# A change to a kernel

A Trainium2 kernel in raw Bass. Each change is traced through the code before it is run; then its result is given, and at the end why.

## The inputs

From the reference program:

~~~python
kernel_name = 'mk_conv_seq_d4_conv_nchw512_r4_b485a4'
~~~

The reference program's inputs, by name, type and shape:

~~~text
x: float32 [2, 128, 16, 16]
L0_conv_gamma: float32 [128]
L0_conv_beta: float32 [128]
L0_conv_wq: float32 [128, 128]
L0_conv_bq: float32 [128]
L0_conv_wk: float32 [128, 128]
L0_conv_bk: float32 [128]
L0_conv_wv: float32 [128, 128]
L0_conv_bv: float32 [128]
L0_conv_wp: float32 [128, 128]
L0_conv_bp: float32 [128]
L1_conv_Wq: float32 [16, 128]
L1_conv_bq: float32 [16]
L1_conv_Wk: float32 [16, 128]
L1_conv_bk: float32 [16]
L1_conv_Wv: float32 [128, 128]
L1_conv_bv: float32 [128]
L1_conv_gamma_pam: float32 [1]
L1_conv_gamma_cam: float32 [1]
L2_conv_Wq: float32 [192, 128]
L2_conv_Wk: float32 [192, 128]
L2_conv_Wv: float32 [128, 128]
L2_conv_Wout: float32 [128, 128]
L2_conv_bout: float32 [128]
L3_conv_norm_g: float32 [128, 1, 1]
L3_conv_q_w: float32 [128, 128]
L3_conv_q_dw: float32 [128, 1, 3, 3]
L3_conv_k_w: float32 [128, 128]
L3_conv_k_dw: float32 [128, 1, 3, 3]
L3_conv_v_w: float32 [128, 128]
L3_conv_v_dw: float32 [128, 1, 3, 3]
L3_conv_out_w: float32 [128, 128]
L3_conv_out_norm_g: float32 [128, 1, 1]
L3_conv_ff_g1: float32 [128, 1, 1]
L3_conv_ff_w1: float32 [256, 128]
L3_conv_ff_g2: float32 [256, 1, 1]
L3_conv_ff_w2: float32 [128, 256]
~~~

## The kernel

This version passes the check below. Parts that the changes do not touch are left out, as marked.

~~~python
import concourse.bass as bass
from concourse import mybir
from contextlib import ExitStack
NB = 2
C = 128
H = W = 16
N = H * W
NT = N // 128
CQ = C // 8
HEADS, D = 8, 16
QUAD = 32
HG = C // QUAD
# ... lines 13 to 15 left out
TAPS = 9
# ... lines 17 to 29 left out
PACK_C = [("w1x1T", 3 * C), ("cmean", C), ("headmask", C), ("outwT", C), ("w1T", HID), ("w2T", HID), ("kdw", TAPS), ("vdw", TAPS)]
# ... lines 31 to 36 left out
def build(nc, x, pack_a, pack_b, pack_c, taps, out):
# ... lines 38 to 41 left out
    with ExitStack() as ctx:
# ... lines 43 to 59 left out
        tapw = sb("tapw", [128, TAPS * C])
        convw = sb("convw", [128, TAPS, C])
# ... lines 62 to 121 left out
        vprod = [p2[n // NT][:, n % NT, :].rearrange("p (h w) -> p h w", h=H) for n in range(TAPS - 1)]
# ... lines 123 to 149 left out
        NAMES = """a2_in warm_set vec a_in x_in b_in c_in tap_in zeroed mhalf_set wg_done conv_w wpv_p wpv_w bias0_w gbv_w outw_c w1g_w w1c_w
# ... lines 151 to 154 left out
            x3_d x3T_p ve3_d rs3_d mean3_p xc3_d rb3_p f_d k3m_d ek_d ekT_p ekT_d v3_d qs_d eq_d qn_d qT_p qT_d
# ... lines 156 to 185 left out
        def _(pool):
# ... lines 187 to 206 left out
            for t in range(TAPS):
# ... lines 208 to 219 left out
            def v_sums(first, last):
                def stage(b):
                    for n in range(first, last):
                        (oy, ox), (iy, ix) = shifted(*CENTRE_FIRST[n])
                        pool.wait_ge(s["vprod_d"], TAPS * b + n + 1)
                        if n > 1:
                            pool.wait_ge(s["vsum_d"], (TAPS - 1) * b + n - 1)
# ... lines 227 to 231 left out
            for stage, b in ((rs2_widen, 0), (root3, 0), (v_sums(1, 6), 0), (root3, 1), (v_sums(6, TAPS), 0), (v_sums(1, TAPS), 1),
# ... lines 233 to 235 left out
        def _(act):
# ... lines 237 to 302 left out
            def rb2_evac(b):
                act.wait_ge(s["rb2_p"], b + 1)
                nc.scalar.activation(rb2[b][:, :], LA[b][:, 0:N], ACT.Copy).then_inc(s["rb2_d"], 1)
            def rs2_widen(b):
                act.wait_ge(s["rs2_d"], b + 1)
                nc.scalar.activation(rsx2[b][:, :, :, :], rsum2[b][:, :, :].unsqueeze(3).broadcast_to([128, NT, HEADS, D]),
                                     ACT.Copy).then_inc(s["rsx2_d"], 1)
            def shift_edges(b):
                act.wait_ge(s["f_d"], b + 1)
                act.wait_ge(s["zeroed"], 3 * NB)
                nc.scalar.activation(fsh[0][b][:, 1:H + 1, 1:W], fsh[1][b][:, 1:H + 1, 0:W - 1], ACT.Copy).then_inc(s["f0_d"], 1)
                nc.scalar.activation(fsh[2][b][:, 1:H + 1, 0:W - 1], fsh[1][b][:, 1:H + 1, 1:W], ACT.Copy).then_inc(s["f2_d"], 1)
            def v_products(first, last):
                def stage(b):
                    act.wait_ge(s["v1x1_p"], b + 1)
                    act.wait_ge(s["t2_p"], STEPS)
                    for n in range(first, last):
                        if b and n:
                            act.wait_ge(s["vsum_d"], n)
                        dst = vprod[n - 1] if n else vacc[b][:, :, :]
                        nc.scalar.activation(dst, LC[b][:, 0:N].rearrange("p (h w) -> p h w", h=H), ACT.Copy,
                                             scale=tap("vdw", *CENTRE_FIRST[n])).then_inc(s["vprod_d"], 1)
                return stage
            def q_exp(b):
                act.wait_ge(s["qs_d"], b + 1)
                nc.scalar.activation(eq[b][:, :, :, :], qs[b][:, :, :, :], ACT.Exp).then_inc(s["eq_d"], 1)
            def k_exp(b):
                act.wait_ge(s["k3m_d"], b + 1)
                nc.scalar.activation(ek[b][:, :], kc[b][:, :], ACT.Exp, bias=nmk[b][:, :],
                                     accum_out=sumk[b][:, :]).then_inc(s["ek_d"], 1)
            def ekT_evac(b):
                act.wait_ge(s["ekT_p"], b + 1)
                nc.scalar.activation(ekT[b][:, :, :], tiles(LB[b], 4)[:, 0:NT, :], ACT.Copy).then_inc(s["ekT_d"], 1)
            def v3_evac(b):
                act.wait_ge(s["v3_p"], b + 1)
                nc.scalar.activation(v3[b][:, :, :], tiles(LD[b], 4)[:, 0:NT, :], ACT.Copy).then_inc(s["v3_d"], 1)
            def qT_evac(b):
                act.wait_ge(s["qT_p"], b + 1)
                nc.scalar.activation(qT[b][:, :], LB[b][:, 0:N], ACT.Copy).then_inc(s["qT_d"], 1)
            def o3_tanh(b):
                act.wait_ge(s["o3_p"], b + 1)
                nc.scalar.activation(th[b][:, :], LA[b][:, 0:N], ACT.Tanh, scale=0.5).then_inc(s["th_d"], 1)
            def yc_evac(b):
                act.wait_ge(s["yc_p"], b + 1)
                nc.scalar.activation(ycg[b][:, :], LC[b][:, 0:N], ACT.Copy, scale=A("out_norm_g")).then_inc(s["ycg_d"], 1)
            def gelu_table(b):
                act.wait_ge(s["mhalf_set"], 1)
                nc.scalar.activation(gelu_first[:, :], mhalf[:, 0:1], ACT.Gelu).then_inc(s["table_set"], 1)
            def gelu(b):
                act.wait_ge(s["rs5_d"], b + 1)
                act.wait_ge(s["h_p"], b + 1)
                for t in range(NT):
                    nc.scalar.activation(h3[b][:, t, :], tiles(LD[b])[:, t, :], ACT.Gelu,
                                         scale=rs3[b][:, 2, t:t + 1]).then_inc(s["h_d"], 1)
            def hT_evac(b):
                act.wait_ge(s["hT_p"], b + 1)
                nc.scalar.activation(hT3[b][:, :, :], tiles(LC[b]), ACT.Copy).then_inc(s["hT_d"], 1)
            def rb6_evac(b):
                act.wait_ge(s["rb6_p"], b + 1)
                nc.scalar.activation(rb4[b][:, :], LB[b][:, 0:N], ACT.Copy).then_inc(s["rb6_d"], 1)
            def first_parts(b):
                act.wait_ge(s["q2_d"], NB)
                act.wait_ge(s["k2_d"], NB)
                for n, src in enumerate((q2[1], k2[1])):
                    nc.scalar.activation(parts2[n][:, 0, :], src[:, :], ACT.Copy).then_inc(s["part_d"], 1)
            def second_parts(b):
                for n in range(2):
                    act.wait_ge(s["rest_d"], n + 1)
                    nc.scalar.activation(parts2[n][:, 1, :], rest2[n][:, :], ACT.Copy).then_inc(s["part_d"], 1)
            between = {11: rb2_evac, 17: shift_edges}
            v2_evac(0)
            first_parts(1)
            second_parts(1)
            for u in range(STEPS + LAG):
                if u >= LAG and (u - LAG) % 2:
                    head_evac(u - LAG)
                if u < STEPS:
                    head_exps(u)
                if u == 0:
                    v2_evac(1)
# ... lines 383 to 390 stand in the diff
        def _(dve):
            counts = {}
            def vec_done(name):
                counts.setdefault(name, []).append(sum(len(c) for c in counts.values()) + 1)
            def vec_at(name, nth):
                return counts[name][nth - 1]
            def vec_last(name):
                return counts[name][-1]
            def norm_stats(b, n, src, ready, ve_d, count):
                for t in range(NT):
                    dve.wait_ge(ready, count(t))
                    nc.vector.bn_stats(st3[b][:, n, t, :], src(t)).then_inc(s["vec"], 1)
                    vec_done("st")
                dve.wait_ge(s["vec"], vec_last("st"))
                for t in range(NT):
                    nc.vector.bn_aggr(mv3[b][:, n, t, :], st3[b][:, n, t, :]).then_inc(s["vec"], 1)
                    vec_done("mv")
                dve.wait_ge(s["vec"], vec_last("mv"))
                nc.vector.tensor_scalar_add(ve3[b][:, n, :], mv3[b][:, n, :, 1], EPS_LN).then_inc(ve_d, 1)
            def row_max(b, scores, ready, nm, max_d):
                dve.wait_ge(ready, b + 1)
                nc.vector.tensor_reduce(nm, tiles(scores), AX.X, ALU.max, negate=True).then_inc(max_d, 1)
            nc.vector.memset(warm[:, :], 0.0).then_inc(s["warm_set"], 1)
            for b in range(NB):
                dve.wait_ge(s["x_in"], 32)
                nc.vector.bn_stats(st0[b][:, :], x0[b][:, :]).then_inc(s["vec"], 1)
                vec_done("st0")
            for b in range(NB):
                dve.wait_ge(s["vec"], vec_at("st0", b + 1))
                nc.vector.bn_aggr(mv0[:, b, :], st0[b][:, :]).then_inc(s["vec"], 1)
                vec_done("mv0")
            for b in range(NB):
                dve.wait_ge(s["vec"], vec_at("mv0", b + 1))
                nc.vector.scalar_tensor_tensor(mv0[:, b, 1:2], mv0[:, b, 0:1], mv0[:, b, 0:1], mv0[:, b, 1:2],
                                               ALU.mult, ALU.add).then_inc(s["gin0_d"], 1)
            dve.wait_ge(s["g0_p"], 1)
            nc.vector.tensor_copy(gs0[:, :, :].rearrange("p b m -> p (b m)"), bank[0][:, 0:2 * NB]).then_inc(s["vec"], 1)
            vec_done("g0")
            dve.wait_ge(s["vec"], vec_at("g0", 1))
            nc.vector.scalar_tensor_tensor(nm0[:, :], gs0[:, :, 0], -1.0, gs0[:, :, 0], ALU.mult, ALU.mult).then_inc(s["vec"], 1)
            vec_done("nm0")
            dve.wait_ge(s["vec"], vec_at("nm0", 1))
            nc.vector.scalar_tensor_tensor(ve0[:, :], gs0[:, :, 1], EPS_GN, nm0[:, :], ALU.add, ALU.add).then_inc(s["ve0_d"], 1)
            dve.wait_ge(s["rstd0_d"], 1)
            nc.vector.tensor_scalar_mul(a0[:, :], rstd0[:, :], A("gamma")).then_inc(s["vec"], 1)
            vec_done("a0")
            dve.wait_ge(s["vec"], vec_at("a0", 1))
            nc.vector.tensor_mul(ma0[:, :], a0[:, :], gs0[:, :, 0]).then_inc(s["vec"], 1)
            vec_done("ma0")
            dve.wait_ge(s["vec"], vec_at("ma0", 1))
            nc.vector.tensor_scalar(nb0[:, :], ma0[:, :], A("beta"), None, ALU.subtract).then_inc(s["vec"], 1)
            vec_done("b0")
            dve.wait_ge(s["vec"], vec_at("b0", 1))
            for b in range(NB):
                nc.vector.tensor_scalar(hn0[b][:, :], x0[b][:, :], a0[:, b:b + 1], nb0[:, b:b + 1],
                                        ALU.mult, ALU.subtract).then_inc(s["hn0_d"], 1)
            dve.wait_ge(s["wpv_p"], 1)
            nc.vector.tensor_copy(wpvT[:, :], bank[3][:, 0:C]).then_inc(s["wpv_w"], 1)
            nc.vector.tensor_add(bias0[:, :], bank[3][:, C:C + 1], A("bp0")).then_inc(s["bias0_w"], 1)
            def q0_evac(b):
                dve.wait_ge(s["q0_p"], b + 1)
                nc.vector.tensor_scalar(q0[b][:, :], bank[4 * b][:, 0:N], A("bq0"), float(C) ** -0.5,
                                        ALU.add, ALU.mult).then_inc(s["q0_d"], 1)
            def xb0_sum(b):
                dve.wait_ge(s["bias0_w"], 1)
                nc.vector.tensor_scalar_add(xb0[b][:, :], x0[b][:, :], bias0[:, :]).then_inc(s["vec"], 1)
                vec_done("xb0")
            def max0(b):
                row_max(b, bank[4 * b + 3], s["s0_p"], nmax[b][:, 0:NT], s["max0_d"])
            def sums0(b):
                dve.wait_ge(s["e0_d"], NT * (b + 1))
                nc.vector.reciprocal(rsum0[b][:, :], psum_[b][:, 0:NT]).then_inc(s["rs0_d"], 1)
            def p0T_evac(b):
                dve.wait_ge(s["t0_p"], b + 1)
                nc.vector.tensor_copy(pT0[b][:, :, :], tiles(bank[4 * b])).then_inc(s["pT0_d"], 1)
            def centre_ff(b):
                dve.wait_ge(s["w2m_p"], 1)
                nc.vector.tensor_sub(w1c[:, :], w1g[:, :], bank[5][:, 0:HID]).then_inc(s["w1c_w"], 1)
                for j in range(2):
                    nc.vector.scalar_tensor_tensor(w2c[:, j, :], bank[5][:, HID:HID + C], -0.5, w2g[:, j, :],
# ... lines 471 to 580 left out
            def f_norm(b):
# ... lines 582 to 584 left out
                nc.vector.tensor_mul(fsh[1][b][:, 1:H + 1, :], xc3[b][:, :].rearrange("p (h w) -> p h w", h=H),
                                     LA[b][:, 0:N].rearrange("p (h w) -> p h w", h=H)).then_inc(s["f_d"], 1)
            def k_taps(b, first=0, last=TAPS):
                dve.wait_ge(s["k1x1_p"], b + 1)
                k1x1 = LB[b][:, 0:N].rearrange("p (h w) -> p h w", h=H)
                for n in range(first, last):
# ... lines 591 to 594 left out
                    if n >= 2:
                        dve.wait_ge(s["vec"], vec_at("ktap", TAPS * b + n - 1))
# ... lines 597 to 602 left out
                if last < TAPS:
                    return
                dve.wait_ge(s["vec"], vec_at("ktap", TAPS * (b + 1)))
# ... lines 606 to 610 left out
            def k_taps_0(b):
                k_taps(b, 0, 3)
            def k_taps_3(b):
                k_taps(b, 3, 6)
            def k_taps_6(b):
                k_taps(b, 6, 8)
            def k_taps_8(b):
                k_taps(b, 8, TAPS)
            def heads(t, b):
                return t[b][:, :, :].unsqueeze(3).broadcast_to([128, NT, HEADS, D])
            def q_max(b):
                dve.wait_ge(s["q3_p"], b + 1)
                q = tiles(LA[b], 4)[:, 0:NT, :].rearrange("p t (h d) -> p t h d", h=HEADS)
                nc.vector.tensor_reduce(mq[b][:, :, :], q, AX.X, ALU.max).then_inc(s["vec"], 1)
                vec_done("mq")
                dve.wait_ge(s["vec"], vec_at("mq", b + 1))
                nc.vector.tensor_tensor(qs[b][:, :, :, :], q, heads(mq, b), ALU.subtract).then_inc(s["qs_d"], 1)
            def q_norm(b):
                dve.wait_ge(s["eq_d"], b + 1)
                nc.vector.reduce_sum(sq[b][:, :, :], eq[b][:, :, :, :], AX.X).then_inc(s["vec"], 1)
                vec_done("sq")
                dve.wait_ge(s["vec"], vec_at("sq", b + 1))
                nc.vector.reciprocal(rq[b][:, :, :], sq[b][:, :, :]).then_inc(s["vec"], 1)
                vec_done("rq")
                dve.wait_ge(s["vec"], vec_at("rq", b + 1))
                nc.vector.tensor_tensor(qn[b][:, :, :, :], eq[b][:, :, :, :], heads(rq, b), ALU.mult).then_inc(s["qn_d"], 1)
            def k_sums(b):
                dve.wait_ge(s["ek_d"], b + 1)
                nc.vector.reciprocal(rsk[b][:, 0:1], sumk[b][:, :]).then_inc(s["vec"], 1)
                vec_done("rkr")
                dve.wait_ge(s["vec"], vec_at("rkr", b + 1))
                nc.vector.tensor_scalar(rsk[b][:, 1:2], rsk[b][:, 0:1], D ** -0.5, None, ALU.mult).then_inc(s["vec"], 1)
                vec_done("rk")
            def context(b):
                dve.wait_ge(s["ctx_p"], b + 1)
                dve.wait_ge(s["vec"], vec_at("rk", b + 1))
                nc.vector.scalar_tensor_tensor(cm[b][:, :], LC[b][:, 0:C], rsk[b][:, 1:2], K("headmask"),
                                               ALU.mult, ALU.mult).then_inc(s["cm_d"], 1)
            def silu(b):
                dve.wait_ge(s["th_d"], b + 1)
                nc.vector.scalar_tensor_tensor(s3[b][:, :], th[b][:, :], 1.0, LA[b][:, 0:N],
                                               ALU.add, ALU.mult).then_inc(s["s3_d"], 1)
            def y_stats(b):
                norm_stats(b, 1, lambda t: tiles(LD[b], 4)[:, t, :], s["yT_p"], s["ve4_d"], lambda t: b + 1)
            def x4_sum(b):
                dve.wait_ge(s["rb4_p"], b + 1)
                dve.wait_ge(s["ycg_d"], b + 1)
                nc.vector.tensor_mul(x4a[b][:, :], LB[b][:, 0:N], ycg[b][:, :]).then_inc(s["vec"], 1)
                vec_done("x4a")
                dve.wait_ge(s["vec"], vec_at("x4a", b + 1))
                nc.vector.tensor_add(x4[b][:, :], x4a[b][:, :], x3[b][:, :]).then_inc(s["x4_d"], 1)
            def x4_stats(b):
                norm_stats(b, 2, lambda t: tiles(LA[b], 4)[:, t, :], s["x4T_p"], s["ve5_d"], lambda t: b + 1)
            def h_stats(b):
                norm_stats(b, 3, lambda t: h3[b][:, t, :], s["h_d"], s["ve6_d"], lambda t: NT * b + t + 1)
            def y_sum(b):
                dve.wait_ge(s["ff_p"], b + 1)
                dve.wait_ge(s["rb6_d"], b + 1)
                nc.vector.tensor_mul(fo[b][:, :], LA[b][:, 0:N], rb4[b][:, :]).then_inc(s["vec"], 1)
                vec_done("fo")
                dve.wait_ge(s["vec"], vec_at("fo", b + 1))
                nc.vector.tensor_add(y[b][:, :], fo[b][:, :], x4[b][:, :]).then_inc(s["y_d"], 1)
            def rests(b):
                for n, src in enumerate((q2[1], k2[1])):
                    dve.wait_ge(s["part_d"], n + 1)
                    nc.vector.tensor_sub(rest2[n][:, :], src[:, :], parts2[n][:, 0, :]).then_inc(s["rest_d"], 1)
            def third_parts(b):
                for n in range(2):
                    dve.wait_ge(s["part_d"], n + 3)
                    nc.vector.tensor_sub(parts2[n][:, 2, :], rest2[n][:, :], parts2[n][:, 1, :]).then_inc(s["parts_d"], 1)
            between = {8: head_sums, 12: o2_norm, 13: x3_sum, 14: x3_stats, 16: f_norm}
            for u in range(STEPS + LAG):
                if u == 0:
                    rests(1)
                if u < STEPS:
                    head_max(u)
                if u == 0:
                    third_parts(1)
                if u == 1:
                    xb2_sums()
                if u >= LAG and (u - LAG) % 2 == 0:
                    head_evac(u - LAG)
# ... lines 693 to 700 stand in the diff
        def _(pe):
            def spread(dst, rows, width=128):
                return nc.tensor.transpose(dst, rows, ident)
            def transposes(dst, src, done, ready=None, count=0):
                for t in range(NT):
                    if ready is not None:
                        pe.wait_ge(ready, count + t + 1)
                    for i in range(NT):
                        last = nc.tensor.transpose(tiles(dst)[:, i, t * 128:(t + 1) * 128],
                                                   src[:, t, i * 128:(i + 1) * 128], ident)
                last.then_inc(done, 1)
            def keep_clock(n, dst):
                for _ in range(n):
                    nc.tensor.matmul(dst[:, :], warm[:, 0:128], warm[:, :], start=True, stop=True)
            pe.wait_ge(s["warm_set"], 1)
            keep_clock(9, bank[7])
            pe.wait_ge(s["a_in"], 16)
            pe.wait_ge(s["gin0_d"], NB)
            nc.tensor.matmul(bank[0][:, 0:2 * NB], A("gmean"), mv0[:, :, :].rearrange("p b m -> p (b m)"),
                             start=True, stop=True).then_inc(s["g0_p"], 1)
            keep_clock(4, bank[7])
            pe.wait_ge(s["a2_in"], 16)
            nc.tensor.matmul(bank[3][:, 0:C], A("wv0"), A("wpT0"), start=True, stop=True)
            nc.tensor.matmul(bank[3][:, C:C + 1], A("wpT0"), A("bv0"), start=True, stop=True).then_inc(s["wpv_p"], 1)
            def q0_product(b):
                pe.wait_ge(s["hn0_d"], b + 1)
                nc.tensor.matmul(bank[4 * b][:, 0:N], A("wqT0"), hn0[b][:, :], start=True, stop=True).then_inc(s["q0_p"], 1)
            def k0_product(b):
                nc.tensor.matmul(bank[4 * b + 1][:, 0:N], A("wkT0"), hn0[b][:, :], start=True, stop=True).then_inc(s["k0_p"], 1)
            def v0_product(b):
                pe.wait_ge(s["wpv_w"], 1)
                for t in range(NT):
                    last = nc.tensor.matmul(bank[4 * b + 2][:, t * C:(t + 1) * C], hn0[b][:, t * 128:(t + 1) * 128], wpvT[:, :],
                                            start=True, stop=True)
                last.then_inc(s["v0_p"], 1)
            def scores0(b):
                pe.wait_ge(s["q0_d"], b + 1)
                pe.wait_ge(s["k0_d"], b + 1)
                pe.wait_ge(s["bias0_w"], 1)
                for t in range(NT):
                    last = nc.tensor.matmul(tiles(bank[4 * b + 3])[:, t, :], q0[b][:, t * 128:(t + 1) * 128], k0[b][:, :],
                                            start=True, stop=True)
                last.then_inc(s["s0_p"], 1)
            def ff_means(b):
                pe.wait_ge(s["c_in"], 16)
                pe.wait_ge(s["w1g_w"], 1)
                pe.wait_ge(s["w2g_w"], 2)
                pe.wait_ge(s["k0_d"], NB)
                nc.tensor.matmul(bank[5][:, 0:HID], K("cmean"), w1g[:, :], start=True, stop=True)
                for j in range(2):
                    last = nc.tensor.matmul(bank[5][:, HID:HID + C], K("cmean"), w2g[:, j, :], start=(j == 0), stop=(j == 1))
                last.then_inc(s["w2m_p"], 1)
            def p0_transposes(b):
                transposes(bank[4 * b], p0[b], s["t0_p"], s["e0_d"], NT * b)
            def row_scale(b, rs, rb_p):
                for t in range(NT):
                    last = spread(bank[4 * b + 1][:, t * 128:(t + 1) * 128], rs[b][:, t:t + 1].broadcast_to([128, 128]))
                last.then_inc(rb_p, 1)
            def scale0(b):
                pe.wait_ge(s["rs0_d"], b + 1)
                if b == 1:
                    pe.wait_ge(s["w2c_w"], 2)
                row_scale(b, rsum0, s["rb0_p"])
            def mix0(b):
                pe.wait_ge(s["v0_d"], b + 1)
                pe.wait_ge(s["pT0b_d"] if b else s["pT0_d"], 1)
                for i in range(NT):
                    last = nc.tensor.matmul(bank[4 * b + 2][:, 0:N], v0[b][:, i, :], pT0[b][:, i, :], start=(i == 0), stop=(i == NT - 1))
                last.then_inc(s["pv0_p"], 1)
            def qk1_product(b):
                pe.wait_ge(s["b_in"], 16)
                pe.wait_ge(s["x1_d"], b + 1)
                nc.tensor.matmul(bank[4 * b][0:2 * QUAD, 0:N], B("wqkT1"), x1[b][:, :], start=True, stop=True).then_inc(s["qk1_p"], 1)
            def v1_product(b):
                for t in range(NT):
                    last = nc.tensor.matmul(bank[4 * b + 3][:, t * C:(t + 1) * C], x1[b][:, t * 128:(t + 1) * 128], B("wvT1"),
                                            start=True, stop=True)
                last.then_inc(s["v1_p"], 1)
            def scores1(b):
                pe.wait_ge(s["q1_d"], b + 1)
# ... lines 781 to 839 left out
                    pe.wait_ge((s["q2_d"], s["k2_d"], s["v2_d"])[u], (1, 1, NG)[u])
                else:
                    pe.wait_ge(s["e2_d"], NT * (u - S2_BANKS + 1))
                if b == 0:
                    pe.wait_ge(s["k2_d"], 1)
                    pe.wait_ge(s["qh2_d"], u + 1)
                    queries, keys = qh2, k2[b][:, :]
                else:
                    pe.wait_ge(s[f"stacks{h % NG}_in"], 16 * 2)
                    queries, keys = stack2[0], stack2[1][:, h, :]
                for t in range(NT):
                    last = nc.tensor.matmul(tiles(bank[u % S2_BANKS])[:, t, :], queries[:, h, t * 128:(t + 1) * 128], keys,
                                            start=True, stop=True)
                last.then_inc(s["s2_p"], 1)
            def head_transposes(u):
                pe.wait_ge(s["e2_d"], NT * (u + 1))
                if u < T2_BANKS:
                    pe.wait_ge((s["q2_d"], s["k2_d"])[u], NB)
                else:
                    pe.wait_ge(s["pT2e_d"] if u % 2 == 0 else s["pT2o_d"], (u - T2_BANKS) // 2 + 1)
                transposes(bank[4 + u % T2_BANKS], p2[u % P2_RING], s["t2_p"])
            def group_mix(grp):
                b, g = divmod(grp, NG)
                pe.wait_ge(s["pT2e_d"], 2 * (grp + 1))
                pe.wait_ge(s["pT2o_d"], 2 * (grp + 1))
                pe.wait_ge(s["v2_d"], NG * (b + 1))
                for kt in range(NT):
                    for i in range(HG):
                        last = nc.tensor.matmul(bank[4 * b + 3][QUAD * i:QUAD * (i + 1), 0:N],
                                                v2[b][:, kt, g * C + QUAD * i:g * C + QUAD * (i + 1)],
                                                pT2[(grp * HG + i) % PT2_RING][:, kt, :], start=(g == 0 and kt == 0),
                                                stop=(g == NG - 1 and kt == NT - 1), tile_position=(0, QUAD * i), skip_group_check=True)
                last.then_inc(s["pv2_p"], 1)
            def keep_before_v(b):
                keep_clock(3, LD[b][:, :])
            def keep_before_rb4(b):
                keep_clock(3, LB[b][:, :])
            def keep_before_rb6(b):
                keep_clock(3, LB[b][:, :])
            def last_mix(b):
                group_mix(NG * (b + 1) - 1)
            def column_spread(dst, rows, done):
                for t in range(NT):
                    last = spread(dst[:, t * 128:(t + 1) * 128], rows(t))
                last.then_inc(done, 1)
            def rb2_spread(b):
                pe.wait_ge(s["rsx2_d"], b + 1)
                pe.wait_ge(s["v2_d"], NG * NB)
                column_spread(LA[b], lambda t: rsx2[b][:, t, :, :].rearrange("p h d -> p (h d)"), s["rb2_p"])
            def w2_out(b):
                pe.wait_ge(s["o2_d"], b + 1)
                nc.tensor.matmul(LA[b][:, 0:N], B("wout"), o2[b][:, :], start=True, stop=True).then_inc(s["w2_p"], 1)
            def x3_transposes(b):
                pe.wait_ge(s["x3_d"], b + 1)
                for t in range(NT):
                    last = nc.tensor.transpose(LA[b][:, t * C:(t + 1) * C], x3[b][:, t * 128:(t + 1) * 128], ident)
                last.then_inc(s["x3T_p"], 1)
                nc.tensor.matmul(LB[b][:, 0:N], K("cmean"), x3[b][:, :], start=True, stop=True).then_inc(s["mean3_p"], 1)
            def rb3_spread(b):
                pe.wait_ge(s["rs3_d"], b + 1)
                column_spread(LA[b], lambda t: rs3[b][:, 0, t:t + 1].broadcast_to([128, 128]), s["rb3_p"])
            def k_1x1(b):
                pe.wait_ge(s["f_d"], b + 1)
                nc.tensor.matmul(LB[b][:, 0:N], wg[:, 0:C], fsh[1][b][:, 1:H + 1, :].rearrange("p h w -> p (h w)"),
                                 start=True, stop=True).then_inc(s["k1x1_p"], 1)
            def conv(j, first, last):
                def stage(b):
                    pe.wait_ge(s["conv_w"], TAPS)
                    for n, (dx, dy) in enumerate((dx, dy) for dx in (1, 0, 2) for dy in range(3)):
                        if not first <= n < last:
                            continue
                        if dx == 0:
                            pe.wait_ge(s["f0_d"], b + 1)
                        if dx == 2:
                            pe.wait_ge(s["f2_d"], b + 1)
                        row = dy + j * (H // NT)
                        product = nc.tensor.matmul(LA[b][:, j * C:(j + 1) * C],
                                                   fsh[dx][b][:, row:row + H // NT, :].rearrange("p h w -> p (h w)"),
                                                   convw[:, 3 * dy + dx, :], start=(n == 0), stop=(n == TAPS - 1))
                    if j == NT - 1 and last == TAPS:
# ... lines 920 to 925 stand in the diff
                pe.wait_ge(s["vsum_d"], (TAPS - 1) * (b + 1))
                pe.wait_ge(s["pT2o_d"], STEPS // 2)
                for t in range(NT):
                    last = nc.tensor.transpose(LD[b][:, t * C:(t + 1) * C],
                                               vacc[b][:, t * (H // NT):(t + 1) * (H // NT), :].rearrange("p h w -> p (h w)"), ident)
                last.then_inc(s["v3_p"], 1)
            def ek_transposes(b):
                pe.wait_ge(s["ek_d"], b + 1)
                for t in range(NT):
                    last = nc.tensor.transpose(LB[b][:, t * C:(t + 1) * C], ek[b][:, t * 128:(t + 1) * 128], ident)
                last.then_inc(s["ekT_p"], 1)
            def ctx_product(b):
                pe.wait_ge(s["ekT_d"], b + 1)
                pe.wait_ge(s["v3_d"], b + 1)
                for t in range(NT):
                    last = nc.tensor.matmul(LC[b][:, 0:C], ekT[b][:, t, :], v3[b][:, t, :], start=(t == 0), stop=(t == NT - 1))
                last.then_inc(s["ctx_p"], 1)
            def q_transposes(b):
                pe.wait_ge(s["qn_d"], b + 1)
                pe.wait_ge(s["ekT_d"], b + 1)
                for t in range(NT):
                    last = nc.tensor.transpose(LB[b][:, t * 128:(t + 1) * 128],
                                               qn[b][:, t, :, :].rearrange("p h d -> p (h d)"), ident)
                last.then_inc(s["qT_p"], 1)
            def o3_product(b):
                pe.wait_ge(s["cm_d"], b + 1)
                pe.wait_ge(s["qT_d"], b + 1)
                nc.tensor.matmul(LA[b][:, 0:N], cm[b][:, :], qT[b][:, :], start=True, stop=True).then_inc(s["o3_p"], 1)
            def y_products(b):
                pe.wait_ge(s["outw_c"], 1)
                pe.wait_ge(s["s3_d"], b + 1)
                for t in range(NT):
                    last = nc.tensor.matmul(LD[b][:, t * C:(t + 1) * C], s3[b][:, t * 128:(t + 1) * 128], outwc[:, :],
                                            start=True, stop=True)
                last.then_inc(s["yT_p"], 1)
                nc.tensor.matmul(LC[b][:, 0:N], outwc[:, :], s3[b][:, :], start=True, stop=True).then_inc(s["yc_p"], 1)
            def rb4_spread(b):
                pe.wait_ge(s["rs4_d"], b + 1)
                column_spread(LB[b], lambda t: rs3[b][:, 1, t:t + 1].broadcast_to([128, 128]), s["rb4_p"])
            def h_products(b):
                pe.wait_ge(s["x4_d"], b + 1)
                pe.wait_ge(s["w1c_w"], 1)
                for t in range(NT):
                    last = nc.tensor.transpose(LA[b][:, t * C:(t + 1) * C], x4[b][:, t * 128:(t + 1) * 128], ident)
                last.then_inc(s["x4T_p"], 1)
                for t in range(NT):
                    last = nc.tensor.matmul(tiles(LD[b])[:, t, :], x4[b][:, t * 128:(t + 1) * 128], w1c[:, :], start=True, stop=True)
                last.then_inc(s["h_p"], 1)
            def h_transposes(b):
                pe.wait_ge(s["h_d"], NT * (b + 1))
                transposes(LC[b], h3[b], s["hT_p"])
            def ff_product(b):
                pe.wait_ge(s["hT_d"], b + 1)
                for j in range(2):
                    last = nc.tensor.matmul(LA[b][:, 0:N], w2c[:, j, :], hT3[b][:, j, :], start=(j == 0), stop=(j == 1))
                last.then_inc(s["ff_p"], 1)
            def rb6_spread(b):
                pe.wait_ge(s["rs6_d"], b + 1)
                column_spread(LB[b], lambda t: rs3[b][:, 3, t:t + 1].broadcast_to([128, 128]), s["rb6_p"])
            keep_in_heads = {10: 2, 11: 3}
            between = {11: rb2_spread, 13: w2_out, 14: x3_transposes, 16: rb3_spread, 17: k_1x1}
            for u in range(STEPS + LAG):
                if u < STEPS:
                    head_scores(u)
                if u == 0:
                    v2_product(1)
                if u in keep_in_heads:
                    keep_clock(keep_in_heads[u], bank[6])
                if u >= LAG:
                    head_transposes(u - LAG)
                if u > LAG and (u - LAG - 1) % HG == HG - 1:
                    group_mix((u - LAG - 1) // HG)
# ... lines 998 to 1004 stand in the diff
                             (ff_product, 0), (rb6_spread, 0), (keep_before_rb6, 1), (rb6_spread, 1), (ff_product, 1)):
                stage(b)
def _embedding():
    import numpy as np
    f = np.float32
    nf = nt = EMB // 4
    ln_x = np.concatenate([np.array([-2.0], f), np.log2(np.arange(1, H * nf, dtype=f))])
    ln_x = ln_x.reshape(H, nf).T * np.arange(1, nf + 1, dtype=f)[:, None]
    freq = np.stack([np.cos(ln_x), np.sin(ln_x)], axis=1).reshape(2 * nf, H).astype(f)
    k = np.arange(0, nt, dtype=f) + f(0.5)
    xs = np.arange(0, nt * W, dtype=f).reshape(W, nt).T
    theta = (k[:, None] * xs / f(W * nt) * f(6.283185307179586)).astype(f)
    time = np.stack([np.cos(theta), np.sin(theta)], axis=1).reshape(2 * nt, W).astype(f)
    freq = np.broadcast_to(freq[:, :, None], (2 * nf, H, W))
    time = np.broadcast_to(time[:, None, :], (2 * nt, H, W))
    return np.concatenate([freq, time], axis=0).reshape(EMB, N)
def _layout(inputs):
    import numpy as np
    g = {k: np.asarray(v) for k, v in inputs.items()}
    f = np.float32
    def pad(w):
        return np.concatenate([w, np.zeros((w.shape[0], QUAD - w.shape[1]), f)], axis=1)
    cols = {
        "ident": np.eye(C, dtype=f),
        "gmean": np.kron(np.eye(C // GN_GROUP, dtype=f), np.full((GN_GROUP, GN_GROUP), 1.0 / GN_GROUP, f)),
        "wqT0": g["L0_conv_wq"].T, "wkT0": g["L0_conv_wk"].T, "wv0": g["L0_conv_wv"], "wpT0": g["L0_conv_wp"].T,
        "gamma": g["L0_conv_gamma"], "beta": g["L0_conv_beta"], "bq0": g["L0_conv_bq"], "bk0": g["L0_conv_bk"],
        "bv0": g["L0_conv_bv"], "bp0": g["L0_conv_bp"], "bq1": g["L1_conv_bq"], "bk1": g["L1_conv_bk"],
        "bv1": g["L1_conv_bv"], "gpam": np.broadcast_to(g["L1_conv_gamma_pam"], (C,)),
        "gcam": np.broadcast_to(g["L1_conv_gamma_cam"], (C,)), "bout": g["L2_conv_bout"],
        "norm_g": g["L3_conv_norm_g"].reshape(C), "out_norm_g": g["L3_conv_out_norm_g"].reshape(C),
        "ff_g1": g["L3_conv_ff_g1"].reshape(C), "ff_g2": g["L3_conv_ff_g2"].reshape(2, C).T,
        "wqkT1": np.concatenate([pad(g["L1_conv_Wq"].T), pad(g["L1_conv_Wk"].T)], axis=1), "wvT1": g["L1_conv_Wv"].T,
        "wqx": g["L2_conv_Wq"][:C], "wkx": g["L2_conv_Wk"][:C], "wqe": g["L2_conv_Wq"][C:], "wke": g["L2_conv_Wk"][C:],
        "emb": _embedding(), "headcol": np.kron(np.eye(HEADS, dtype=f), np.ones((D, 1), f)),
        "wv2": g["L2_conv_Wv"], "wout": g["L2_conv_Wout"],
        "w1x1T": np.concatenate([g["L3_conv_k_w"].T, g["L3_conv_q_w"].T, g["L3_conv_v_w"].T], axis=1),
        "cmean": np.full((C, C), 1.0 / C, f),
        "headmask": np.kron(np.eye(HEADS, dtype=f), np.ones((D, D), f)),
        "kdw": g["L3_conv_k_dw"].reshape(C, TAPS), "vdw": g["L3_conv_v_dw"].reshape(C, TAPS),
        "outwT": g["L3_conv_out_w"].T, "w1T": g["L3_conv_ff_w1"].T,
        "w2T": g["L3_conv_ff_w2"].T.reshape(2, C, C).transpose(1, 0, 2).reshape(C, 2 * C),
    }
    def pack(names):
        at, width = places(names)
        o = np.zeros((128, width), f)
        for name, (lo, hi) in at.items():
            a = cols[name].reshape(cols[name].shape[0], hi - lo)
            o[:a.shape[0], lo:hi] = a
        return o
    taps = g["L3_conv_q_dw"].reshape(C, TAPS).T
    return {"x": g["x"], "pack_a": pack(PACK_A), "pack_b": pack(PACK_B), "pack_c": pack(PACK_C),
            "taps": np.ascontiguousarray(taps.reshape(TAPS * C))}
def kernel(**inputs):
    import numpy as _np
    import concourse.bacc as _bacc
    from concourse import mybir as _mybir
    from concourse.bass_utils import run_bass_kernel_spmd as _run
    nc = _bacc.Bacc("TRN2", target_bir_lowering=False, num_devices=1)
    arrays, args = {}, []
    for name, a in _layout(inputs).items():
        a = _np.ascontiguousarray(a)
        arrays[f"in_{name}"] = a
        args.append(nc.dram_tensor(f"in_{name}", a.shape, _mybir.dt.from_np(a.dtype), kind="ExternalInput").ap())
    args.append(nc.dram_tensor("out_0", (NB, C, H, W), _mybir.dt.float32, kind="ExternalOutput").ap())
    build(nc, *args)
    return _run(nc, [arrays], core_ids=[0]).results[0]["out_0"]
~~~

## The check

Each version is built for the chip and then run in the instruction-level simulator with its race detector on. The run must end, and the outputs must be finite and agree with the reference within bounds. A version can fail by a data race, a semaphore race, a deadlock, NaN or inf, wrong values, a read of memory that it has not written, or a refusal by the build. The simulator fills memory that was never written with NaN and refuses most reads of bytes that still belong to an earlier tile.

## Change 1, to the kernel above

~~~diff
--- before.py
+++ after.py
@@ -383,8 +383,8 @@
                 if u in between:
                     between[u](0)
             for stage, b in ((rs2_widen, 1), (v_products(0, 4), 0), (rb2_evac, 1), (v_products(4, TAPS), 0), (k_exp, 0),
-                             (shift_edges, 1), (q_exp, 0), (v_products(0, TAPS), 1), (ekT_evac, 0), (qT_evac, 0), (v3_evac, 0),
-                             (k_exp, 1), (q_exp, 1), (ekT_evac, 1), (v3_evac, 1), (qT_evac, 1), (o3_tanh, 0),
+                             (shift_edges, 1), (v_products(0, 2), 1), (q_exp, 0), (v_products(2, TAPS), 1), (ekT_evac, 0), (qT_evac, 0), (v3_evac, 0),
+                             (q_exp, 1), (k_exp, 1), (ekT_evac, 1), (v3_evac, 1), (qT_evac, 1), (o3_tanh, 0),
                              (o3_tanh, 1), (gelu_table, 1), (yc_evac, 0), (yc_evac, 1), (gelu, 0), (gelu, 1), (hT_evac, 0), (hT_evac, 1), (rb6_evac, 0), (rb6_evac, 1)):
                 stage(b)
         @block.vector
@@ -693,8 +693,8 @@
                 if u in between:
                     between[u](0)
             for stage, b in ((head_sums, 1), (k_taps_0, 0), (k_taps_3, 0), (o2_norm, 1), (k_taps_6, 0), (x3_sum, 1), (x3_stats, 1),
-                             (k_taps_8, 0), (f_norm, 1), (q_max, 0), (k_sums, 0), (k_taps_0, 1), (q_norm, 0), (k_taps_3, 1), (k_taps_6, 1), (k_taps_8, 1),
-                             (q_max, 1), (context, 0), (q_norm, 1), (k_sums, 1), (context, 1), (silu, 0), (silu, 1), (y_stats, 0), (y_stats, 1),
+                             (k_taps_8, 0), (f_norm, 1), (q_max, 0), (k_sums, 0), (k_taps_0, 1), (q_norm, 0), (k_taps_3, 1), (k_taps_6, 1), (q_max, 1),
+                             (k_taps_8, 1), (context, 0), (q_norm, 1), (k_sums, 1), (context, 1), (silu, 0), (silu, 1), (y_stats, 0), (y_stats, 1),
                              (x4_sum, 0), (x4_sum, 1), (x4_stats, 0), (x4_stats, 1), (h_stats, 0), (h_stats, 1), (y_sum, 0), (y_sum, 1)):
                 stage(b)
         @block.tensor
@@ -920,6 +920,7 @@
                         product.then_inc(s["q3_p"], 1)
                 return stage
             def v_1x1(b):
+                pe.wait_ge(s["f_d"], b + 1)
                 nc.tensor.matmul(LC[b][:, 0:N], wg[:, 2 * C:3 * C], fsh[1][b][:, 1:H + 1, :].rearrange("p h w -> p (h w)"),
                                  start=True, stop=True).then_inc(s["v1x1_p"], 1)
             def v_transposes(b):
@@ -998,7 +999,7 @@
                 if u in between:
                     between[u](0)
             for stage, b in ((v_1x1, 0), (last_mix, 1), (rb2_spread, 1), (conv(0, 0, 5), 0), (w2_out, 1), (conv(0, 5, 8), 0), (x3_transposes, 1), (conv(0, 8, TAPS), 0), (conv(1, 0, 7), 0),
-                             (rb3_spread, 1), (conv(1, 7, TAPS), 0), (k_1x1, 1), (v_1x1, 1), (conv(0, 0, TAPS), 1), (ek_transposes, 0), (conv(1, 0, TAPS), 1), (v_transposes, 0), (q_transposes, 0),
+                             (rb3_spread, 1), (conv(1, 7, TAPS), 0), (v_1x1, 1), (k_1x1, 1), (conv(0, 0, TAPS), 1), (ek_transposes, 0), (conv(1, 0, TAPS), 1), (v_transposes, 0), (q_transposes, 0),
                              (keep_before_v, 1), (ctx_product, 0), (ek_transposes, 1), (keep_before_v, 1), (v_transposes, 1), (q_transposes, 1), (ctx_product, 1), (o3_product, 0),
                              (o3_product, 1), (y_products, 0), (y_products, 1), (keep_before_rb4, 1),
                              (rb4_spread, 0), (rb4_spread, 1), (h_products, 0), (h_products, 1), (keep_before_rb6, 1), (h_transposes, 0), (h_transposes, 1),
~~~

### Trace

1. Hunks in order.
- ACT list: `v_products(0, TAPS), 1` is split into `(0, 2)` before `q_exp(0)` and `(2, TAPS)` after it. `q_exp(1)` and `k_exp(1)` swap. Touches vacc[1], vprod, LC[1], qs/eq, kc/ek, vprod_d, eq_d, ek_d.
- DVE list: `q_max(1)` moves ahead of `k_taps_8(1)`. Touches LA[1], LB[1], mq, qs and `vec`.
- PE: `v_1x1` gains `pe.wait_ge(s["f_d"], b + 1)`.
- PE list: `v_1x1(1)` moves ahead of `k_1x1(1)`. Touches LC[1], LB[1], v1x1_p, k1x1_p.

2. Split products. The old stage ran n = 0..8, and the two new calls run n = 0,1 and 2..8. The entry waits `v1x1_p >= 2` and `t2_p >= STEPS` simply repeat. Batch 0 leaves vprod_d at 9. Batch 1 n=0 makes 10, n=1 makes 11, n=8 makes 18. The Pool waits for `TAPS * b + n + 1`, which is 11 for b=1, n=1 and 18 for n=8. The counts agree.

3. Can a product overwrite vprod before it is summed? At b=1, n=1 the destination is vprod[0] after `vsum_d >= 1`. At n=4 it is vprod[3] after 4, and at n=8 vprod[7] after 8. Batch 0 contributes 8 sums, as `(TAPS - 1) * b + n - 1` and the total 8 per batch agree. n=0 writes vacc[1], which is separate from vprod. `if b and n` closes this reuse.

4. Does the early part hold up `q_exp(0)` in a cycle? It needs v1x1_p=2, hence f_d=2 from `f_norm(1)`. DVE runs that before `q_max(0)`, and nothing before it waits for eq_d. `shift_edges(1)`, already ahead on ACT, also needs f_d=2. The n=1 product needs vsum_d=1. The Pool gets it from `v_sums(1, 6), 0` after vprod_d=2, issued long before. Its following `root3(1)` feeds `rb3_spread(1)`, which PE issues before `v_1x1(1)`. No circle arises.

5. `v_1x1(1)` without `k_1x1(1)` in front: who orders fsh[1][1]? `f_norm(1)` writes it with `.then_inc(s["f_d"], 1)`, and the added wait is for 2. `k_1x1` carries only that same f_d wait, so LC[1] loses no earlier ordering. `k_1x1(1)` still waits itself before overwriting LB[1]. The added wait for batch 0 asks 1, already met since `k_1x1(0)` ran at u=17.

6. Wait numbers after `q_max(1)` moves. `vec_at` takes numbers from emission order. `k_taps_6(1)` records ktaps 16 and 17 (n=6,7). Then mq's second record is made, and `vec_at("mq", 2)` names it. `k_taps_8(1)` has n=8 and waits for ktap `9 + 8 - 1 = 16`, recorded before mq. The end waits for ktap 18, its own last one. A DVE read after write needs a wait or an explicit drain, and the Trainium skill's VectorE page warns of the stale read otherwise; the mq wait before `tensor_tensor(qs...)` supplies it. The increments still come from one in-order engine.

7. Can `q_max(1)` wait for something behind it? It needs q3_p=2 from `conv(1, 0, TAPS), 1`. PE ahead of that needs f0_d/f2_d=2 from `shift_edges(1)` and, for `ek_transposes(0)`, ek_d=1 from `k_exp(0)`. The latter needs k3m_d=1 from `k_taps_8(0)`, before the move. None needs k3m_d=2. Closed.

8. ACT's swap: `q_exp(1)` wants qs_d=2, now produced before k3m_d=2. Before it ACT needs ekT_p, qT_p and v3_p for batch 0. PE reaches `q_transposes(0)` with qn_d=1 from `q_norm(0)`, before `k_taps_3(1)`, and `v_transposes(0)` with vsum_d=8. Then `k_exp(1)` allows `ek_transposes(1)`. DVE `context(0)` needs ctx_p=1, which PE issues before `ek_transposes(1)`. No cycle.

9. PSUM reuse. `ek_transposes(1)` overwrites LB[1] after ek_d=2, which follows k3m_d=2 and the final tap. `o3_product(1)` overwrites LA[1] after qT_d=2, following qn and both q_max reads. `ctx_product(1)` overwrites LC[1] after v3_d=2, following all products. Consumers of eq and ek wait on `eq_d` and `ek_d` separately, so the swap borrows no order.

10. The definitions of LA..LD, qs, eq, kc and the tap accumulators are left out; no printed line shows sharing among them. Operands, dtypes and allocations are unchanged.

11. Forecast: a pass. The riskiest access is `v_1x1(1)` reading fsh[1][1] first, closed by its new `f_d` wait; the interleaved tap numbering is closed by `vec_at`.

Verdict before the run: it passes the check (chance of passing: 93 in 100).

### Result

The version passed the check.

## Why change 1 passed

A near version failed with a data race:

~~~text
RaceCondition: Single-core race (core 0)
WRITE(fsh1_1) without proper synchronization with prior op READ(fsh1_1) which is PE instruction #265, but this WRITE is only synchronized with PE instructions through #262.
Prior Instruction I-1284 :  PE Matmult out=[dt.float32@bank0_set:[[512, 128], [1, 256]]] in=[dt.float32@fsh1_1_set+16:[[288, 128], [1, 256]], dt.float32@wg_set+256:[[384, 128], [1, 128]]] start_tensor_calc=True stop_tensor_calc=True tile_size=(128, 128) tile_position=(0, 0)  update:S[v1x1_p]++1
[cut]
~~~

From that version to this one:

~~~diff
--- before.py
+++ after.py
@@ -921,4 +921,5 @@
                 return stage
             def v_1x1(b):
+                pe.wait_ge(s["f_d"], b + 1)
                 nc.tensor.matmul(LC[b][:, 0:N], wg[:, 2 * C:3 * C], fsh[1][b][:, 1:H + 1, :].rearrange("p h w -> p (h w)"),
                                  start=True, stop=True).then_inc(s["v1x1_p"], 1)
~~~

The easiest place to break is the PE list, where `v_1x1(1)` now precedes `k_1x1(1)`. Both read `fsh[1][b][:, 1:H + 1, :]`, which `f_norm` writes and signals with `.then_inc(s["f_d"], 1)`. In the old order `k_1x1` made PE wait for `f_d` first, and PE's in-order issue carried that wait to `v_1x1`. After the swap, the `rs3_d` wait in `rb3_spread(1)` and the batch 0 conv waits do not order `v_1x1(1)` behind the write of batch 1. The new `pe.wait_ge(s["f_d"], b + 1)` asks for 2 and restores it.

The near version lacks only this line. Its message names a matmul that reads `fsh1_1`, writes `bank0` and increments `v1x1_p`, PE instruction #265, which is `v_1x1(1)`. The WRITE is ordered with PE only through #262. The write is likely the `tensor_mul` of `f_norm(1)`: it depends on the earlier `rb3_spread(1)`, not on this matmul, so nothing orders the pair.

The other moves hold by their own waits. `k_taps_8(1)` waits for the tap numbered 16, recorded before `q_max(1)`. The split products keep `vsum_d >= n`.

The rule comes from the code and the message: a consumer moved ahead of the one that carried the wait must carry it itself, unless a wait that its engine has already passed orders it behind the write.

On a chip. No chip run of this version is shown, and a pass in the simulator leaves that open.

The trace in hindsight. The forecast was right. Step 5 decided it: it asked who orders `fsh[1][1]` once `k_1x1(1)` no longer runs first, and closed on the added wait for 2. The near run confirms that this wait is needed. Recounts agree: `vprod_d` 10, 11 and 18 for batch 1, taps 16 and 17 from `k_taps_6(1)`, the wait for 16 in `k_taps_8(1)` and the final wait for 18. Step 7's source of `k3m_d`, step 6's tap records and step 10's buffer identities rest on left-out lines. The pass settles, for the checker, the cycle doubts of steps 4, 7 and 8 and the sharing doubt of step 10.

To carry over. When a reorder on one engine moves a reader ahead of the instruction whose wait had covered both, check that the reader waits itself for the producer's semaphore, at the value for its own batch, or that a wait its engine has already passed orders it behind the write.
